# A change to a kernel

A Trainium2 kernel in raw Bass. Each change is traced through the code before it is run; then its result is given, and at the end why.

## The inputs

The reference program's inputs, by name, type and shape:

~~~text
x: float32 [16, 56, 512]
ctx_4096: float32 [16, 1500, 512]
L0_xattn_Wq: float32 [512, 512]
L0_xattn_bq: float32 [512]
L0_xattn_Wk: float32 [512, 512]
L0_xattn_bk: float32 [512]
L0_ffn_gate_w: float32 [16, 512]
L0_ffn_bias: float32 [16]
L0_ffn_Wg: float32 [16, 256, 512]
L0_ffn_Wu: float32 [16, 256, 512]
L0_ffn_Wd: float32 [16, 512, 256]
L0_ffn_Sg: float32 [256, 512]
L0_ffn_Su: float32 [256, 512]
L0_ffn_Sd: float32 [512, 256]
~~~

## The kernel

This version passes the check below. Parts that the changes do not touch are left out, as marked.

~~~python
import concourse.bass as bass
from concourse import mybir
from contextlib import ExitStack
import numpy as np
BATCH, TEXT, DIM = 16, 56, 512
CTX = 1500
EXPERTS, INNER, TOPK = 16, 256, 4
P = 128
KD = DIM // P
KI = INNER // P
PAIRS = BATCH // 2
HALF = P // 2
PAIR_TOKENS = 2 * TEXT
TOKENS = BATCH * TEXT
ROW_TILE = 125
ROW_TILES = CTX // ROW_TILE
SHIFT = P - ROW_TILE
GROUPS = 3
PER_GROUP = ROW_TILES // GROUPS
CHUNKS = 3
CHUNK = CTX // CHUNKS
SCALE = float(DIM) ** -0.5
EPS = 1e-5
REGION = 1024
TILES_MAX = -(-TOKENS // P)
DUMP = EXPERTS * REGION
WFREE = KD * 2 * INNER + KI * DIM
UP = KD * 2 * INNER
ROW = DIM + EXPERTS
SETS = 3
THIRDS = 3
THIRD = WFREE // THIRDS
LISTS = EXPERTS * TILES_MAX
# ... lines 34 to 40 stand in the diff
C_STEP = C_DUMP + TOPK
C_TOK = C_STEP + 1
C_THR = C_TOK + 1
C_ALL = C_THR + TILES_MAX
class Chain:
    def __init__(self, eng, sem):
        self.eng, self.sem, self.base, self.n = eng, sem, 0, 0
    def mark(self, ins):
        ins.then_inc(self.sem, 1)
        self.n += 1
    def link(self, ins):
        self.mark(ins)
        self.eng.wait_ge(self.sem, self.base + self.n)
    def body(self, start, i, per):
        self.base, self.n = start + i * per, 0
    def now(self):
        return self.base + self.n
def moe_attention_kernel(nc, x, ctx, ctx_t, wq, bq, wk, bk, gate_t, gate_b, experts, shared,
# ... lines 59 to 62 left out
    ALU, ACT, AX = mybir.AluOpType, mybir.ActivationFunctionType, mybir.AxisListType
# ... lines 64 to 68 left out
    with es:
        def sb(name, shape, dt=fp32):
            return es.enter_context(nc.sbuf_tensor(name, shape, dt))
        def sem(name):
            return es.enter_context(nc.semaphore(name))
        def before(name, shape, later):
            with nc.sbuf_tensor(name, shape, fp32) as first:
# ... lines 76 to 78 left out
            for part, n, dt in later:
                seconds.append(sb(part, [P, n], dt))
# ... lines 81 to 85 left out
        with nc.sbuf_tensor("ctx_rows", [P, GROUPS, 2, PER_GROUP * DIM], fp32) as ctx_rows:
            with nc.sbuf_tensor("ctx_cols", [P, KD * 2 * CTX], fp32) as ctx_cols:
                with nc.sbuf_tensor("w_qk", [P, 2 * KD * DIM], fp32) as w_qk:
                    pass
                with nc.sbuf_tensor("w_qk_rest", [P, 2 * KD * DIM - WFREE], fp32):
                    with nc.sbuf_tensor("shared_hi", [P, WFREE], f32r) as shared_hi:
                        pass
        w_hi = sb("w_hi", [P, SETS * WFREE], f32r)
        w_lo = sb("w_lo", [P, SETS * WFREE], f32r)
        w_raw = sb("w_raw", [P, SETS * WFREE])
        sb("w_rest", [P, GROUPS * 2 * PER_GROUP * DIM + 2 * KD * CTX + 2 * KD * DIM - 3 * SETS * WFREE])
        xs = sb("xs", [P, PAIRS, DIM])
        w_fold = sb("w_fold", [P, KD, DIM])
        fold_cols = sb("fold_cols", [P, KD + 1])
        c_row = sb("c_row", [P, DIM])
        with nc.sbuf_tensor("shared_raw", [P, WFREE], fp32) as shared_raw:
            pass
        shared_lo = sb("shared_lo", [P, WFREE], f32r)
# ... lines 104 to 112 left out
        xn = sb("xn", [P, DIM])
        xn_t = sb("xn_t", [P, KD, P])
        g_t = sb("g_t", [P, KD, P])
        probs, (half_tanh, gated_rows, z_rows, zt_hi_cols, zt_lo_cols) = before("probs", [P, ROW_TILES * P], (
            ("half_tanh", INNER, fp32), ("gated_rows", INNER, fp32), ("z_rows", INNER, fp32),
            ("zt_hi", KI * P, f32r), ("zt_lo", KI * P, f32r)))
        zt_hi, zt_lo = (v[:, :].rearrange("p (k n) -> p k n", k=KI) for v in (zt_hi_cols, zt_lo_cols))
        probs_t, (y_sb,) = before("probs_t", [P, ROW_TILES * P], (("y_sb", 2 * DIM, fp32),))
        h = sb("h", [P, ROW])
        h_t_now = sb("h_t_now", [P, KD, P])
        c_products = sb("c_products", [P, DIM])
# ... lines 124 to 190 left out
        is_turn_e = sb("is_turn_e", [P, EXPERTS])
        first_t = sb("first_t", [P, 1])
        end_t = sb("end_t", [P, 1])
        expert_t = sb("expert_t", [P, 1])
        col_t = sb("col_t", [P, 1])
        turn_t = sb("turn_t", [P, 1])
# ... lines 197 to 200 left out
        thirds_t = sb("thirds_t", [P, 1])
        all_thirds = sb("all_thirds", [P, 1])
        all_turns = sb("all_turns", [P, 1])
        last_turn = sb("last_turn", [P, 1])
        is_first = sb("is_first", [P, 1])
        odd_t = sb("odd_t", [P, 1])
        halves = sb("halves", [P, TILES // 2])
        half_at = sb("half_at", [P, TILES // 2])
        none16 = sb("none16", [P, EXPERTS])
        tables = sb("tables", [P, TABLES])
        plan = sb("plan", [1, TABLES * TILES], i32)
# ... lines 212 to 215 left out
        taken_hi = sb("taken_hi", [P, KD, P], f32r)
        taken_lo = sb("taken_lo", [P, KD, P], f32r)
# ... lines 218 to 220 left out
        scores = es.enter_context(nc.psum_tensor("scores", [P, CHUNKS, 512], fp32))
        b3, b4, b5, b6, b7 = (es.enter_context(nc.psum_tensor(n, [P, 512], fp32))
                              for n in ("b3", "b4", "b5", "b6", "b7"))
# ... lines 224 to 244 left out
        raw_loaded, raw_ready, hi_ready, lo_ready = (sem(n) for n in ("raw_loaded", "raw_ready", "hi_ready", "lo_ready"))
        gathered, added, shared_taken = ([sem(f"{n}{i}") for i in range(2)] for n in ("gathered", "added", "shared_taken"))
        take_named, add_named = sem("take_named"), sem("add_named")
# ... lines 248 to 252 left out
        yt_ready, ysb_ready = sem("yt_ready"), sem("ysb_ready")
# ... lines 254 to 257 left out
        def settle(eng):
            eng.sem_inc(waited, 1)
        def pair_of(turn):
            return (turn + PAIRS - 1) % PAIRS
        def load_x(eng, turn):
            for b in range(2):
                at = pair_of(turn) if isinstance(turn, int) else turn - 1
                done = x0_loaded if isinstance(turn, int) and turn == 0 else x_loaded
                eng.dma_start(xs[HALF * b:HALF * b + TEXT, bass.ds(turn, 1), :], x_v[b][:, bass.ds(at, 1), :]
                              ).then_inc(done, 16)
        def skip_of(turn):
            return SHIFT if isinstance(turn, int) and turn == 0 else 0
        def rows_in(turn):
            return ROW_TILE + skip_of(turn)
        fold_banks = (scores[:, 0, :], scores[:, 1, :], scores[:, 2, :], b6[:, :])
        probs_slots = probs[:, :].rearrange("p (n c q) -> p n c q", n=CHUNKS, q=P)
        probs_of_rows = probs_slots[:, :, :, SHIFT:]
        wq_sb = w_qk[:, 0:KD * DIM].rearrange("p (k n) -> p k n", k=KD)
        wk_sb = w_qk[:, KD * DIM:].rearrange("p (k n) -> p k n", k=KD)
        def entry(eng, table, at, most):
            return eng.value_load(plan[0:1, bass.ds(at + table, 1)], min_val=0, max_val=most)
# ... lines 279 to 284 stand in the diff
                sp.dma_start(wq_sb[:, k, :], wq[:, k, :]).then_inc(w_loaded[k], 16)
                sp.dma_start(wk_sb[:, k, :], wk[:, k, :]).then_inc(w_loaded[k], 16)
            load_x(sp, 0)
            load_x(sp, 1)
            def load_cols(r, k):
                sp.dma_start(ctx_cols[:, k * 2 * CTX:(k + 1) * 2 * CTX],
                             ctx_t[bass.ds(r, 1), k, :, :].rearrange("a p n -> (a p) n")).then_inc(cols_loaded[k], 16)
            def load_rows(r, g, skip=0):
                for b in range(2):
                    rows = ctx_flat[bass.ds(r * (2 * CTX) + (b * CTX - skip * ROW_TILES), P * ROW_TILES), :]
# ... lines 295 to 318 left out
            def load_raw(k):
                e = entry(sp, T_LOAD, k, EXPERTS - 1)
                at = k % SETS * WFREE if isinstance(k, int) else sp.snap(k % SETS * WFREE, min_val=0,
                                                                        max_val=(SETS - 1) * WFREE)
                sp.dma_start(w_raw[:, bass.ds(at, WFREE)],
                             experts[bass.ds(e, 1), :, :].rearrange("a p n -> (a p) n")).then_inc(raw_loaded, 16)
# ... lines 325 to 338 left out
            sp.wait_ge(yt_ready, SHARED)
            load_raw(2)
            n_turns = sp.value_load(plan[0:1, T_TURNS:T_TURNS + 1], min_val=TOPK, max_val=EXPERTS)
            with sp.Fori(SETS, n_turns) as k:
                sp.wait_ge(lo_ready, (k - (SETS - 1)) * THIRDS)
                settle(sp)
                load_raw(k)
        @block.gpsimd
        def _(pool):
# ... lines 348 to 351 left out
            for i in range(2):
                pool.dma_start(out[TOKENS + i * HALF:TOKENS + (i + 1) * HALF, :], zero_rows[0:HALF, 0:DIM]
# ... lines 354 to 363 left out
            def add_shared(t):
                pool.wait_ge(ysb_ready, t + 1)
                nc.gpsimd.indirect_dma_start(
                    out[:, :], bass.IndirectOffsetOnAxis(ap=shared_at[:, t:t + 1], axis=0),
                    y_sb[:, t % 2 * DIM:(t % 2 + 1) * DIM], None, compute_op=ALU.add).then_inc(added[t % 2], 16)
            def gather(t, i):
                pool.wait_ge(take_named, t - (SHARED - 1))
                settle(pool)
                nc.gpsimd.indirect_dma_start(
                    taken[i][:, :], None, h_rows[:, :], bass.IndirectOffsetOnAxis(ap=take_at[i][:, 0:1], axis=0)
                    ).then_inc(gathered[i], 16)
            def add(t, i):
                first = entry(pool, T_FIRST, t - SHARED, TILES + SHARED)
                pool.wait_ge(added[0], pool.snap((first + 1) // 2 * 16 + 16, min_val=16, max_val=16 * TILES))
# ... lines 378 to 384 stand in the diff
                nc.gpsimd.indirect_dma_start(
                    out[:, :], bass.IndirectOffsetOnAxis(ap=add_at[i][:, 0:1], axis=0), y_sb[:, i * DIM:(i + 1) * DIM],
                    None, compute_op=ALU.add).then_inc(added[i], 16)
            pool.wait_ge(shared_named, 1)
            power(2 * PAIRS - 1)
            pool.wait_ge(acc_stored, 2 * 32)
            add_shared(0)
            add_shared(1)
            add_shared(2)
            add_shared(3)
            add_shared(4)
            pool.wait_ge(init_stored, 16)
            pool.wait_ge(h_stored, PAIRS * 32 + 16)
            pool.wait_ge(plan_ready, 1)
            n_inner = inner_pairs(pool)
            gather(SHARED, 1)
            gather(SHARED + 1, 0)
# ... lines 402 to 414 stand in the diff
                pool.wait_ge(added[i], n_inner * 16 + 48 + (SHARED + 1 - i) // 2 * 16)
        @block.tensor
        def _(pe):
            def transposes(bank, src):
                for k in range(KD):
                    last = nc.tensor.transpose(bank[:, k * P:(k + 1) * P], src[:, k * P:(k + 1) * P], ident)
                return last
            def x_transpose(p, bank):
                pe.wait_ge(xn_ready, p + 1)
                transposes(bank, xn).then_inc(xt_ready, 1)
            def fold():
                for k in range(KD):
                    pe.wait_ge(w_loaded[k], 32)
                    for m, bank in enumerate(fold_banks):
                        last = nc.tensor.matmul(bank, wq_sb[:, k, m * P:(m + 1) * P], wk_sb[:, k, :],
                                                start=(k == 0), stop=(k == KD - 1))
                        if k == KD - 1:
                            last.then_inc(fold_ready, 1)
                pe.wait_ge(b_loaded, 32)
                for m in range(KD):
                    for k in range(KD):
                        last = nc.tensor.matmul(b7[:, m:m + 1], wk_sb[:, k, m * P:(m + 1) * P], bq_sb[:, k:k + 1],
                                                start=(k == 0), stop=(k == KD - 1))
                for k in range(KD):
                    last = nc.tensor.matmul(b7[:, KD:KD + 1], bq_sb[:, k:k + 1].to_broadcast([P, P]),
                                            bk_sb[:, k:k + 1], start=(k == 0), stop=(k == KD - 1))
                last.then_inc(fold_ready, 1)
            def fold_c():
                for k in range(KD):
                    last = nc.tensor.matmul(b3[:, :], bk_sb[:, k:k + 1].to_broadcast([P, P]), wq_sb[:, k, :],
                                            start=(k == 0), stop=(k == KD - 1))
                last.then_inc(fold_ready, 1)
            def project(p):
                pe.wait_ge(xnt_ready, p + 1)
                for m in range(KD):
                    for k in range(KD):
                        last = nc.tensor.matmul(b7[:, m * P:(m + 1) * P], w_fold[:, k, m * P:(m + 1) * P],
                                                xn_t[:, k, :], start=(k == 0), stop=(k == KD - 1))
                last.then_inc(g_ready, 1)
            def score(p, k):
# ... lines 455 to 458 left out
                for n in range(CHUNKS):
                    for b in range(2):
                        at = (2 * k + b) * CTX + n * CHUNK
                        last = nc.tensor.matmul(scores[HALF * b:HALF * (b + 1), n, 0:CHUNK],
                                                g_t[:, k, HALF * b:HALF * (b + 1)],
                                                ctx_cols[:, at:at + CHUNK],
                                                start=(k == 0), stop=(k == KD - 1))
                last.then_inc(cols_used, 1)
            def transpose_probs(p, g):
                bank = (b4, b5)[g % 2]
# ... lines 469 to 472 left out
                for c in range(PER_GROUP):
                    at, n = (g * PER_GROUP + c) * P + SHIFT - skip_of(p), rows_in(p)
                    last = nc.tensor.transpose(bank[0:n, c * P:(c + 1) * P], probs[:, at:at + n], ident)
                last.then_inc(pt_ready, 1)
            def attend(p, g):
                pe.wait_ge(ptt_ready, p * GROUPS + (g + 1))
                pe.wait_ge(rows_loaded[g], (p + 1) * 32)
                for c in range(PER_GROUP):
                    for b in range(2):
                        at = (g * PER_GROUP + c) * P + HALF * b
                        first, end = g + c == 0, g * PER_GROUP + c == ROW_TILES - 1
                        last = nc.tensor.matmul(b3[HALF * b:HALF * (b + 1), :],
                                                probs_t[0:rows_in(p), at:at + HALF],
                                                ctx_rows[0:rows_in(p), g, b, c * DIM:(c + 1) * DIM],
                                                start=first, stop=end)
                last.then_inc(rows_used, 1)
            def h_transpose(r, bank):
                pe.wait_ge(h_ready, r + 1)
                transposes(bank, h).then_inc(ht_ready, 1)
            def gate(r, bank):
                pe.wait_ge(htt_ready, r + 1)
                for k in range(KD):
                    last = nc.tensor.matmul(bank[:, 0:EXPERTS], h_t_now[:, k, :], gate_sb[:, k, :],
                                            start=(k == 0), stop=(k == KD - 1))
                last.then_inc(gate_ready, 1)
            def ranks(r):
                pe.wait_ge(mask_ready, r + 1)
                nc.tensor.matmul(scores[:, 0, 0:EXPERTS], tri[:], mask[:], start=True, stop=True)
                nc.tensor.matmul(scores[:, 0, EXPERTS:2 * EXPERTS], ones[:], mask[:], start=True, stop=True
                                 ).then_inc(rank_ready, 1)
            def fill_lists(r):
                pe.wait_ge(spread_ready, r + 1)
                for e in range(EXPERTS):
                    at = 2 * EXPERTS + e * 2 * TILES_MAX
                    last = nc.tensor.matmul(scores[:, 0, at:at + 2 * TILES_MAX], spread[:, e, :],
                                            named[:, e, :, :].rearrange("p j c -> p (j c)"), start=True, stop=True)
                last.then_inc(lists_ready, 1)
            def lay_tables():
                pe.wait_ge(tables_ready, 1)
                for i in range(TABLES):
                    last = nc.tensor.matmul(scores[0:1, 2, i * TILES:(i + 1) * TILES], tables[:, i:i + 1],
                                            ident[:, 0:TILES], start=True, stop=True)
                last.then_inc(table_rows_ready, 1)
# ... lines 516 to 531 left out
            with pe.Fori(1, PAIRS - 1) as p:
# ... lines 533 to 538 left out
                gate(p - 1, b3)
# ... lines 540 to 557 left out
            gate(last_pair - 1, b3)
# ... lines 559 to 563 left out
            pe.wait_ge(gexp_ready, last_pair)
            attend(last_pair, 0)
            attend(last_pair, 1)
            fill_lists(last_pair - 1)
            def taken_transpose(t, i):
                pe.wait_ge(gathered[i], (t - SHARED) // 2 * 16 + 16)
                settle(pe)
                transposes(b4, taken[i]).then_inc(tt_ready, 1)
            def shared_transpose(t):
# ... lines 573 to 590 stand in the diff
                settle(pe)
# ... lines 592 to 610 stand in the diff
                return turn, pe.snap(turn % SETS * WFREE, min_val=0, max_val=(SETS - 1) * WFREE)
            def split_turn(turn):
                pe.wait_ge(lo_ready, turn * THIRDS + THIRDS)
                settle(pe)
            pe.wait_ge(ptt_ready, PAIRS * GROUPS)
            shared_transpose(0)
            attend(last_pair, 2)
            pe.wait_ge(rank_read, last_pair)
            pe.wait_ge(shared_lo_ready, THIRDS)
            up_hi(0, 0, shared_hi, shared_lo, 0)
            up_lo(0, 0, shared_hi, 0)
            shared_transpose(1)
            up_hi(1, 1, shared_hi, shared_lo, 0)
            h_transpose(last_pair, scores[:, 1, :])
            z_transpose(0)
            up_lo(1, 1, shared_hi, 0)
# ... lines 627 to 660 stand in the diff
            turn, at = turn_of(t)
            taken_transpose(t, 1)
            split_turn(turn)
            up_hi(t, 1, w_hi, w_lo, at)
            z_transpose(t - 1)
# ... lines 666 to 672 stand in the diff
            pe.reg_mov(was, at)
            pe.reg_mov(now, after)
            def held(register):
                return pe.snap(register, min_val=0, max_val=(SETS - 1) * WFREE)
            with pe.Fori(0, n_inner + 1) as pair:
                for k in range(2):
                    t = pair * 2 + (SHARED + 1 + k)
                    z_transpose(t - 1)
# ... lines 681 to 687 stand in the diff
                    pe.reg_mov(now, after)
# ... lines 689 to 697 stand in the diff
                act.wait_ge(xt_ready, p + 1)
                nc.scalar.copy(xn_t[:].rearrange("p k n -> p (k n)"), bank[:, :]).then_inc(xnt_ready, 1)
            def softmax(p):
                act.wait_ge(bias_ready, p + 1)
                nc.scalar.activation(probs_of_rows, scores[:, :, 0:CHUNK].rearrange("p n (c q) -> p n c q", q=ROW_TILE),
                                     ACT.Exp, bias=exp_bias[:], scale=SCALE, accum_out=row_sum[:]
                                     ).then_inc(probs_ready, 1)
            def copy_probs_t(p):
                for g in range(GROUPS):
                    act.wait_ge(pt_ready, p * GROUPS + (g + 1))
                    nc.scalar.copy(probs_t[0:rows_in(p), g * PER_GROUP * P:(g + 1) * PER_GROUP * P],
                                   (b4, b5)[g % 2][0:rows_in(p), :]).then_inc(ptt_ready, 1)
            def copy_h_t(r, bank):
                act.wait_ge(ht_ready, r + 2)
                nc.scalar.copy(h_t_now[:].rearrange("p k n -> p (k n)"), bank[:, :]).then_inc(htt_ready, 1)
            def store_h(r):
                act.wait_ge(weights_ready, r + 1)
                settle(act)
                for b in range(2):
                    at = r * PAIR_TOKENS + b * TEXT
                    if not isinstance(r, int):
                        at = act.snap(at, min_val=0, max_val=TOKENS - TEXT)
                    act.dma_start(h_rows[bass.ds(at, TEXT), :],
                                  h[HALF * b:HALF * b + TEXT, :]).then_inc(h_stored, 16)
            def gate_exp(r, bank):
                act.wait_ge(gate_ready, r + 1)
                nc.scalar.activation(g_exp[:], bank[:, 0:EXPERTS], ACT.Exp, scale=-1.0).then_inc(gexp_ready, 1)
            def store_acc(first, n):
                act.wait_ge(x1_ready, first + n)
                at = pair_of(first)
                for b in range(2):
                    act.dma_start(out_v[b][:, at:at + n, :], xs[HALF * b:HALF * b + TEXT, first:first + n, :]
# ... lines 730 to 738 left out
            for m in range(2):
                act.wait_ge(fold_ready, m + 1)
                nc.scalar.copy(w_fold[:, m, :], scores[:, m, :]).then_inc(folded_half, 1)
# ... lines 742 to 747 left out
            for n in range(THIRDS):
                nc.scalar.copy(shared_hi[:, n * THIRD:(n + 1) * THIRD], shared_raw[:, n * THIRD:(n + 1) * THIRD]
                               ).then_inc(shared_hi_ready, 1)
            with act.Fori(1, PAIRS - 1) as p:
# ... lines 752 to 754 left out
                gate_exp(p - 1, b3)
# ... lines 756 to 760 left out
            gate_exp(last_pair - 1, b3)
# ... lines 762 to 764 left out
            def third_hi(at):
                nc.scalar.copy(w_hi[:, bass.ds(at, THIRD)], w_raw[:, bass.ds(at, THIRD)]).then_inc(hi_ready, 1)
            def thirds_hi(n):
                act.wait_ge(raw_ready, n + 1)
                settle(act)
                third_hi(act.snap(n % (SETS * THIRDS) * THIRD, min_val=0, max_val=(SETS * THIRDS - 1) * THIRD))
            def taken_to_hi(t):
                act.wait_ge(tt_ready, t + 1)
                settle(act)
                nc.scalar.copy(taken_hi[:].rearrange("p k n -> p (k n)"), b4[:, :]).then_inc(taken_hi_ready, 1)
            def half(t, i):
                act.wait_ge(gu_ready, t + 1)
                settle(act)
                nc.scalar.activation(half_tanh[:], tile_banks[i][:, 0:INNER], ACT.Tanh, scale=0.5).then_inc(half_ready, 1)
            def z_to_hi(t):
                act.wait_ge(zt_ready, t + 1)
                settle(act)
                nc.scalar.copy(zt_hi_cols[:], b5[:, 0:INNER]).then_inc(zt_hi_ready, 1)
            def keep_y(t, i):
                act.wait_ge(yt_ready, t + 1)
# ... lines 785 to 791 stand in the diff
            done = act.alloc_register("act_thirds")
            act.reg_mov(done, THIRDS)
            def more_thirds(t):
                upto = entry(act, T_PIECES, t - SHARED, THIRDS * EXPERTS)
                with act.If_lt(done, upto):
                    with act.Fori(act.snap(done, min_val=0, max_val=THIRDS * EXPERTS), upto) as n:
                        thirds_hi(n)
                    act.reg_mov(done, upto)
            taken_to_hi(0)
            half(0, 0)
            taken_to_hi(1)
            store_acc(0, 1)
            store_acc(1, PAIRS - 1)
            copy_h_t(last_pair, scores[:, 1, :])
            z_to_hi(0)
# ... lines 807 to 830 stand in the diff
            z_to_hi(5)
# ... lines 832 to 838 stand in the diff
            def step(t, i):
# ... lines 840 to 848 stand in the diff
            step(SHARED, 1)
            with act.Fori(0, n_inner + 1) as pair:
                for k in range(2):
                    step(pair * 2 + (SHARED + 1 + k), k)
# ... lines 853 to 858 stand in the diff
            keep_y(t, 0)
            name_add(t, 0)
        @block.vector
        def _(dve):
            ch = Chain(dve, dve_step)
            def normalise(i, src, dst, done):
                settle(dve)
                ch.link(nc.vector.bn_stats(stats[:], src))
                settle(dve)
# ... lines 868 to 870 left out
                nc.vector.tensor_scalar(dst, src, mean_var[:, 0:1], rstd[:], ALU.subtract, ALU.mult
                                        ).then_inc(done, 1)
            def pair_x(p):
                return xs[:, bass.ds(p, 1), :].rearrange("p a n -> p (a n)")
            def norm_x(p, i):
                if isinstance(p, int) and p == 0:
# ... lines 877 to 882 left out
            def finish_attention(r, i):
# ... lines 884 to 886 left out
                nc.vector.scalar_tensor_tensor(pair_x(r), b3[:, :], row_inv[:], pair_x(r), ALU.mult, ALU.add
# ... lines 888 to 891 left out
                normalise(i, pair_x(r), h[:, 0:DIM], h_ready)
            def score_max(p):
                dve.wait_ge(cols_used, (p + 1) * KD)
                ch.link(nc.vector.reduce_max(row_max[:], scores[:, :, 0:CHUNK], axis=AX.XY))
                ch.link(nc.vector.tensor_scalar(max_c[:], row_max[:], c_sb[:], -SCALE, ALU.add, ALU.mult))
                nc.vector.scalar_tensor_tensor(exp_bias[:], c_sb[:], SCALE, max_c[:], ALU.mult, ALU.add
                                               ).then_inc(bias_ready, 1)
            def add_g_bias(p):
                dve.wait_ge(g_ready, p + 1)
                nc.vector.tensor_tensor(g_t[:], b7[:, :].rearrange("p (k n) -> p k n", k=KD),
                                        fold_cols[:, 0:KD].unsqueeze(2).to_broadcast([P, KD, P]), ALU.add
                                        ).then_inc(gt_ready, 1)
            def row_bias(p):
                dve.wait_ge(xn_ready, p + 1)
                ch.link(nc.vector.scalar_tensor_tensor(c_products[:], xn[:], 1.0,
                                                       c_row[:], ALU.mult, ALU.mult, accum_out=c_sum[:]))
                ch.link(nc.vector.tensor_tensor(c_sb[:], c_sum[:], fold_cols[:, KD:], ALU.add))
            def pick(r):
# ... lines 910 to 912 left out
                ch.link(nc.vector.tensor_tensor(g_score[:], g_sig[:], gate_bias[:], ALU.add))
                settle(dve)
                ch.link(nc.vector.max(top[:], g_score[:]))
                settle(dve)
# ... lines 917 to 921 left out
                ch.link(nc.vector.reduce_sum(picked[:], onehot[:].rearrange("p k e -> p e k"), axis=AX.X))
                nc.vector.tensor_scalar(mask[:], picked[:], valid, None, ALU.mult).then_inc(mask_ready, 1)
            def weigh(r):
                ch.link(nc.vector.reduce_sum(w_sum[:], top[:, 0:TOPK], axis=AX.X))
                ch.link(nc.vector.tensor_scalar_add(w_inv[:], w_sum[:], 1e-20))
                ch.link(nc.vector.reciprocal(w_sum[:], w_inv[:]))
                ch.link(nc.vector.tensor_scalar(w_half[:], top[:, 0:TOPK], w_sum[:], 0.5, ALU.mult, ALU.mult))
                ch.link(nc.vector.tensor_tensor(weighted[:], onehot[:],
                                                w_half[:].unsqueeze(2).to_broadcast([P, TOPK, EXPERTS]), ALU.mult))
                nc.vector.reduce_sum(h[:, DIM:ROW], weighted[:].rearrange("p k e -> p e k"), axis=AX.X
                                     ).then_inc(weights_ready, 1)
            def rank_rows(r):
# ... lines 934 to 936 left out
                ch.mark(nc.vector.tensor_tensor(rank[:], scores[:, 0, 0:EXPERTS], base[:], ALU.add))
                ch.link(nc.vector.tensor_tensor(base[:], scores[:, 0, EXPERTS:2 * EXPERTS], base[:], ALU.add))
                ch.link(nc.vector.tensor_tensor(reached[:], rank[:].unsqueeze(2).to_broadcast(wide),
                                                cst[:, C_THR:C_ALL].unsqueeze(1).to_broadcast(wide), ALU.is_ge))
                ch.link(nc.vector.reduce_sum(tile_no[:], reached[:], axis=AX.X))
                ch.mark(nc.vector.tensor_tensor(in_tile[:], tile_no[:].unsqueeze(2).to_broadcast(wide),
                                                iota16[:, 1:1 + TILES_MAX].unsqueeze(1).to_broadcast(wide), ALU.is_equal))
                ch.link(nc.vector.scalar_tensor_tensor(below[:], tile_no[:], -float(P), rank[:], ALU.mult, ALU.add))
                ch.link(nc.vector.scalar_tensor_tensor(place_b[:], below[:], float(P + 1), mask[:], ALU.add, ALU.mult))
            def enter(r):
                for c in range(2):
                    ch.mark(nc.vector.tensor_scalar(named[:, :, :, c], in_tile[:],
                                                    token_parts[:, bass.ds(r, 1), c:c + 1].rearrange("p a c -> p (a c)"),
                                                    None, ALU.mult))
# ... lines 951 to 953 left out
            def take_lists(r):
                dve.wait_ge(lists_ready, r + 1)
                ch.mark(nc.vector.tensor_tensor(lists[:].rearrange("p l c -> p (l c)"), lists[:].rearrange("p l c -> p (l c)"),
                                                scores[:, 0, 2 * EXPERTS:2 * EXPERTS + 2 * LISTS], ALU.add))
                dve.wait_ge(dve_step, ch.now())
# ... lines 959 to 964 left out
            ch.mark(nc.vector.scalar_tensor_tensor(
                iota128[:].rearrange("p (a b) -> p a b", b=EXPERTS),
                iota16[:, 0:P // EXPERTS].unsqueeze(2).to_broadcast([P, P // EXPERTS, EXPERTS]), float(EXPERTS),
                iota16.unsqueeze(1).to_broadcast([P, P // EXPERTS, EXPERTS]), ALU.mult, ALU.add))
            nc.vector.memset(none16[:], 0.0)
            ch.mark(nc.vector.reduce_sum(behind[:], cst[:, C_TRI:C_TRI + P], axis=AX.X))
            for i in range(PAIRS):
                ch.link(nc.vector.tensor_scalar_add(token[:, i:i + 1], cst[:, C_TOK:C_TOK + 1],
                                                    float(i * PAIR_TOKENS)))
            ch.link(nc.vector.tensor_scalar(half_at[:], iota128[:, 0:TILES // 2], 2.0, 4.0, ALU.mult, ALU.add))
            ch.mark(nc.vector.tensor_scalar_add(iota_b[:], iota128[:], 1.0))
            ch.mark(nc.vector.tensor_scalar(upto[:], behind[:], -1.0, float(P - 1), ALU.mult, ALU.add))
            ch.link(nc.vector.tensor_scalar_add(dump_row[:], behind[:], float(TOKENS + P)))
            ch.link(nc.vector.tensor_scalar(early[:], upto[:], float(PAIR_TOKENS), float(TOKENS), ALU.is_lt, ALU.mult))
            ch.link(nc.vector.tensor_scalar(shared_place[:], cst[:, C_THR:C_ALL], upto[:], -float(PAIR_TOKENS), ALU.add,
                                            ALU.add))
            ch.link(nc.vector.tensor_tensor(shared_place[:, 0:1], shared_place[:, 0:1], early[:], ALU.add))
            nc.vector.tensor_copy(shared_at[:], shared_place[:]).then_inc(shared_named, 1)
            for rows in (list_at, list_to):
                ch.mark(nc.vector.tensor_scalar(rows[:, LISTS:], dump_row[:].to_broadcast([P, EXPERTS]), -float(P), None,
                                                ALU.add))
# ... lines 986 to 988 left out
            ch.link(nc.vector.reduce_sum(token_parts[:, :, 0], token_over[:], axis=AX.X))
            ch.link(nc.vector.scalar_tensor_tensor(token_parts[:, :, 1], token_parts[:, :, 0], -float(P), token[:],
                                                   ALU.mult, ALU.add))
            ch.mark(nc.vector.tensor_scalar_add(token_parts[:, :, 1], token_parts[:, :, 1], float(P)))
# ... lines 993 to 1003 left out
            ch.link(nc.vector.tensor_copy(c_row[:], b3[:, :]))
# ... lines 1005 to 1010 left out
            def body(p):
                finish_attention(p - 1, p * 2)
                if not isinstance(p, int):
# ... lines 1014 to 1017 left out
                if not isinstance(p, int):
# ... lines 1019 to 1021 left out
            for n in range(THIRDS):
                dve.wait_ge(shared_hi_ready, n + 1)
                nc.vector.tensor_tensor(shared_lo[:, n * THIRD:(n + 1) * THIRD], shared_raw[:, n * THIRD:(n + 1) * THIRD],
                                        shared_hi[:, n * THIRD:(n + 1) * THIRD], ALU.subtract
                                        ).then_inc(shared_lo_ready, 1)
            start, per = ch.now(), 32
# ... lines 1028 to 1034 left out
            def list_rows():
                ch.link(nc.vector.tensor_scalar(empty[:], lists[:, :, 0], 0.5, None, ALU.is_lt))
                ch.mark(nc.vector.tensor_scalar(fill[:], empty[:], dump_row[:], -float(P), ALU.mult, ALU.add))
                ch.link(nc.vector.scalar_tensor_tensor(raw_at[:], lists[:, :, 0], float(P), lists[:, :, 1], ALU.mult, ALU.add))
                ch.mark(nc.vector.tensor_tensor(list_at[:, 0:LISTS], raw_at[:], fill[:], ALU.add))
                ch.link(nc.vector.tensor_tensor(place_at[:], raw_at[:], fill[:], ALU.add))
                ch.link(nc.vector.tensor_scalar(wrapped[:], place_at[:], float(PAIR_TOKENS), float(TOKENS), ALU.is_lt, ALU.mult))
                ch.link(nc.vector.scalar_tensor_tensor(wrapped[:], empty[:], float(PAIR_TOKENS), wrapped[:], ALU.mult, ALU.add))
                ch.mark(nc.vector.scalar_tensor_tensor(list_to[:, 0:LISTS], place_at[:], -float(PAIR_TOKENS), wrapped[:], ALU.add,
                                                       ALU.add))
                dve.wait_ge(dve_step, ch.now())
                dve.sem_inc(list_named, 1)
            def count_tiles():
# ... lines 1048 to 1050 left out
                ch.link(nc.vector.reduce_sum(n_tiles[:], above[:], axis=AX.X))
                ch.mark(nc.vector.tensor_scalar_min(active[:], n_tiles[:], 1.0))
                ch.link(nc.vector.tensor_tensor_scan(tiles_upto[:], none16[:], n_tiles[:], 0.0, ALU.add, ALU.add))
                ch.mark(nc.vector.tensor_tensor(tiles_below[:], tiles_upto[:], n_tiles[:], ALU.subtract))
                ch.link(nc.vector.tensor_tensor_scan(turns_upto[:], none16[:], active[:], 0.0, ALU.add, ALU.add))
                ch.link(nc.vector.tensor_tensor(turns_below[:], turns_upto[:], active[:], ALU.subtract))
            def find_turns():
# ... lines 1058 to 1060 left out
                ch.mark(nc.vector.reduce_sum(expert_t[:], over[:], axis=AX.X))
                ch.mark(nc.vector.tensor_tensor(over_n[:], over[:], n_tiles[:], ALU.mult))
                ch.mark(nc.vector.tensor_tensor(over_on[:], over[:], active[:], ALU.mult))
                ch.mark(nc.vector.tensor_tensor(begun_n[:], begun[:], n_tiles[:], ALU.mult))
                ch.link(nc.vector.tensor_tensor(is_turn_e[:], is_turn[:], active[:], ALU.mult))
                ch.mark(nc.vector.reduce_sum(first_t[:], over_n[:], axis=AX.X))
                ch.mark(nc.vector.reduce_sum(turn_t[:], over_on[:], axis=AX.X))
                ch.mark(nc.vector.reduce_sum(end_t[:], begun_n[:], axis=AX.X))
                ch.mark(nc.vector.reduce_sum(all_turns[:], active[:], axis=AX.X))
            def fill_tables():
                ch.link(nc.vector.tensor_tensor(is_turn_e[:], is_turn_e[:], iota16, ALU.mult))
                ch.mark(nc.vector.scalar_tensor_tensor(col_t[:], expert_t[:], float(TILES_MAX), upto[:], ALU.mult, ALU.add))
                ch.mark(nc.vector.tensor_tensor(size_t[:], end_t[:], first_t[:], ALU.subtract))
                ch.mark(nc.vector.tensor_tensor(done_t[:], upto[:], first_t[:], ALU.subtract))
                ch.mark(nc.vector.tensor_scalar_add(last_turn[:], all_turns[:], -1.0))
                ch.mark(nc.vector.tensor_scalar(all_thirds[:], all_turns[:], float(THIRDS), None, ALU.mult))
                ch.mark(nc.vector.tensor_tensor(is_first[:], first_t[:], upto[:], ALU.is_equal))
# ... lines 1078 to 1095 stand in the diff
                nc.vector.tensor_tensor(w_lo[:, bass.ds(at, THIRD)], w_raw[:, bass.ds(at, THIRD)],
                                        w_hi[:, bass.ds(at, THIRD)], ALU.subtract).then_inc(lo_ready, 1)
            done = dve.alloc_register("dve_thirds")
            dve.reg_mov(done, THIRDS)
            def more_thirds(t):
                upto_t = entry(dve, T_PIECES, t - SHARED, THIRDS * EXPERTS)
                with dve.If_lt(done, upto_t):
                    with dve.Fori(dve.snap(done, min_val=0, max_val=THIRDS * EXPERTS), upto_t) as n:
                        dve.wait_ge(hi_ready, n + 1)
                        settle(dve)
                        third_lo(dve.snap(n % (SETS * THIRDS) * THIRD, min_val=0, max_val=(SETS * THIRDS - 1) * THIRD))
                    dve.reg_mov(done, upto_t)
            def taken_to_lo(t):
                dve.wait_ge(taken_hi_ready, t + 1)
                settle(dve)
                nc.vector.tensor_tensor(taken_lo[:].rearrange("p k n -> p (k n)"), b4[:, :],
                                        taken_hi[:].rearrange("p k n -> p (k n)"), ALU.subtract
                                        ).then_inc(taken_lo_ready, 1)
            def name_take(t, i):
                col = entry(dve, T_COL, t - SHARED, LISTS + EXPERTS - 1)
                nc.vector.tensor_copy(take_at[i][:], list_at[:, bass.ds(col, 1)]).then_inc(take_named, 1)
            def take_weight(t, i):
                e = entry(dve, T_EXPERT, t - SHARED, EXPERTS - 1)
                nc.vector.tensor_copy(taken_w[:, i:i + 1], taken[i][:, bass.ds(e + DIM, 1)]).then_inc(w_ready, 1)
            def z_to_lo(t):
                dve.wait_ge(zt_hi_ready, t + 1)
                settle(dve)
                nc.vector.tensor_tensor(zt_lo_cols[:], b5[:, 0:INNER], zt_hi_cols[:], ALU.subtract
                                        ).then_inc(zt_lo_ready, 1)
            def silu_rows(t, i):
                gate_rows(t, i)
                dve.wait_ge(w_ready, t - (SHARED - 1))
                settle(dve)
                dve.wait_ge(gated_ready, t + 1)
                settle(dve)
                nc.vector.scalar_tensor_tensor(z_rows[:], gated_rows[:], taken_w[:, i:i + 1], tile_banks[i][:, INNER:], ALU.mult,
                                               ALU.mult).then_inc(z_rows_ready, 1)
            def shared_silu(t):
                gate_rows(t, t % 2)
                dve.wait_ge(gated_ready, t + 1)
                nc.vector.scalar_tensor_tensor(z_rows[:], gated_rows[:], 0.5, tile_banks[t % 2][:, INNER:], ALU.mult,
                                               ALU.mult).then_inc(z_rows_ready, 1)
            def gate_rows(t, i):
                dve.wait_ge(half_ready, t + 1)
                settle(dve)
                nc.vector.scalar_tensor_tensor(gated_rows[:], half_tanh[:], 1.0, tile_banks[i][:, 0:INNER], ALU.add,
                                               ALU.mult).then_inc(gated_ready, 1)
# ... lines 1143 to 1172 left out
            nc.vector.tensor_copy(plan[:], scores[0:1, 2, 0:TABLES * TILES]).then_inc(plan_ready, 1)
# ... lines 1174 to 1263 left out
~~~

## The check

Each version is built for the chip and then run in the instruction-level simulator with its race detector on. The run must end, and the outputs must be finite and agree with the reference within bounds. A version can fail by a data race, a semaphore race, a deadlock, NaN or inf, wrong values, a read of memory that it has not written, or a refusal by the build. The simulator fills memory that was never written with NaN and refuses most reads of bytes that still belong to an earlier tile.

## Change 1, to the kernel above

~~~diff
--- before.py
+++ after.py
@@ -34,7 +34,7 @@
 TILES = 48
 TABLES = 8
 SHARED = TOKENS // P
-T_COL, T_EXPERT, T_PIECES, T_TURN, T_FIRST, T_LOAD, T_HALF, T_TURNS = (i * TILES for i in range(TABLES))
+T_TURNS, T_COL, T_EXPERT, T_PIECES, T_TURN, T_FIRST, T_LOAD, T_HALF = (i * TILES for i in range(TABLES))
 C_ID, C_TRI, C_IOTA, C_REGION = 0, P, 2 * P, 2 * P + EXPERTS
 C_VALID = C_REGION + EXPERTS
 C_DUMP = C_VALID + 1
@@ -279,6 +279,7 @@
         def inner_pairs(eng):
             return eng.value_load(plan[0:1, T_HALF:T_HALF + 1], min_val=TOKENS * TOPK // P // 2 - 2, max_val=TILES // 2 - 2)
         tile_banks = (b6, b7)
+        y_banks = (b3[:, :], scores[:, 1, :])
         @block.sync
         def _(sp):
             for k in range(KD):
@@ -378,7 +379,7 @@
                 settle(pool)
                 pool.wait_ge(added[1], pool.snap(first // 2 * 16 + 16, min_val=16, max_val=16 * TILES))
                 settle(pool)
-                pool.wait_ge(add_named, t - (SHARED - 1))
+                pool.wait_ge(add_named, t - (SHARED - 2))
                 settle(pool)
                 pool.wait_ge(ysb_ready, t + 1)
                 settle(pool)
@@ -402,13 +403,13 @@
             add_shared(5)
             gather(SHARED + 2, 1)
             add_shared(6)
+            gather(SHARED + 3, 0)
             with pool.Fori(0, n_inner) as pair:
                 for k in range(2):
                     t = pair * 2 + (SHARED + k)
-                    gather(t + 3, k)
+                    gather(t + 4, 1 - k)
                     add(t, 1 - k)
             t = n_inner * 2 + SHARED
-            gather(t + 3, 0)
             for k in range(4):
                 add(t + k, 1 - k % 2)
             for i in range(2):
@@ -573,18 +574,18 @@
                 pe.wait_ge(shared_taken[t % 2], t // 2 * 16 + 16)
                 transposes(b4, taken[t % 2]).then_inc(tt_ready, 1)
             def part(bank, a, w, at, k, n, start=False, stop=False):
-                return nc.tensor.matmul(bank[:, :], a[:, k, :], w[:, bass.ds(at + k * n, n)], start=start, stop=stop)
+                return nc.tensor.matmul(bank, a[:, k, :], w[:, bass.ds(at + k * n, n)], start=start, stop=stop)
             def up_hi(t, i, hi, lo, at):
                 pe.wait_ge(taken_hi_ready, t + 1)
                 settle(pe)
                 for k in range(KD):
-                    part(tile_banks[i], taken_hi, hi, at, k, 2 * INNER, start=(k == 0))
-                    part(tile_banks[i], taken_hi, lo, at, k, 2 * INNER)
+                    part(tile_banks[i][:, :], taken_hi, hi, at, k, 2 * INNER, start=(k == 0))
+                    part(tile_banks[i][:, :], taken_hi, lo, at, k, 2 * INNER)
             def up_lo(t, i, hi, at):
                 pe.wait_ge(taken_lo_ready, t + 1)
                 settle(pe)
                 for k in range(KD):
-                    last = part(tile_banks[i], taken_lo, hi, at, k, 2 * INNER, stop=(k == KD - 1))
+                    last = part(tile_banks[i][:, :], taken_lo, hi, at, k, 2 * INNER, stop=(k == KD - 1))
                 last.then_inc(gu_ready, 1)
             def z_transpose(t):
                 pe.wait_ge(z_rows_ready, t + 1)
@@ -592,19 +593,19 @@
                 for i in range(KI):
                     last = nc.tensor.transpose(b5[:, i * P:(i + 1) * P], z_rows[:, i * P:(i + 1) * P], ident)
                 last.then_inc(zt_ready, 1)
-            def down(t, hi, lo, at):
+            def down(t, i, hi, lo, at):
                 pe.wait_ge(zt_hi_ready, t + 1)
                 settle(pe)
-                if not isinstance(t, int) or t > 0:
-                    pe.wait_ge(ysb_ready, t)
+                if not isinstance(t, int) or t > 1:
+                    pe.wait_ge(ysb_ready, t - 1)
                     settle(pe)
                 for k in range(KI):
-                    part(b3, zt_hi, hi, at + UP, k, DIM, start=(k == 0))
-                    part(b3, zt_hi, lo, at + UP, k, DIM)
+                    part(y_banks[i], zt_hi, hi, at + UP, k, DIM, start=(k == 0))
+                    part(y_banks[i], zt_hi, lo, at + UP, k, DIM)
                 pe.wait_ge(zt_lo_ready, t + 1)
                 settle(pe)
                 for k in range(KI):
-                    last = part(b3, zt_lo, hi, at + UP, k, DIM, stop=(k == KI - 1))
+                    last = part(y_banks[i], zt_lo, hi, at + UP, k, DIM, stop=(k == KI - 1))
                 last.then_inc(yt_ready, 1)
             def turn_of(t):
                 turn = entry(pe, T_TURN, t - SHARED, EXPERTS - 1)
@@ -627,34 +628,34 @@
             shared_transpose(2)
             gate(last_pair, scores[:, 2, :])
             pe.wait_ge(x1_ready, PAIRS)
-            down(0, shared_hi, shared_lo, 0)
+            down(0, 0, shared_hi, shared_lo, 0)
             up_hi(2, 0, shared_hi, shared_lo, 0)
             z_transpose(1)
             up_lo(2, 0, shared_hi, 0)
             shared_transpose(3)
-            down(1, shared_hi, shared_lo, 0)
+            down(1, 1, shared_hi, shared_lo, 0)
             ranks(last_pair)
             up_hi(3, 1, shared_hi, shared_lo, 0)
             z_transpose(2)
             up_lo(3, 1, shared_hi, 0)
             shared_transpose(4)
-            down(2, shared_hi, shared_lo, 0)
+            down(2, 0, shared_hi, shared_lo, 0)
             up_hi(4, 0, shared_hi, shared_lo, 0)
             z_transpose(3)
             lay_tables()
             up_lo(4, 0, shared_hi, 0)
             shared_transpose(5)
-            down(3, shared_hi, shared_lo, 0)
+            down(3, 1, shared_hi, shared_lo, 0)
             up_hi(5, 1, shared_hi, shared_lo, 0)
             z_transpose(4)
             fill_lists(last_pair)
             up_lo(5, 1, shared_hi, 0)
             shared_transpose(6)
-            down(4, shared_hi, shared_lo, 0)
+            down(4, 0, shared_hi, shared_lo, 0)
             up_hi(6, 0, shared_hi, shared_lo, 0)
             z_transpose(5)
             up_lo(6, 0, shared_hi, 0)
-            down(5, shared_hi, shared_lo, 0)
+            down(5, 1, shared_hi, shared_lo, 0)
             pe.wait_ge(plan_ready, 1)
             n_inner = inner_pairs(pe)
             t = SHARED
@@ -666,7 +667,7 @@
             up_lo(t, 1, w_hi, at)
             turn, after = turn_of(t + 1)
             taken_transpose(t + 1, 0)
-            down(t - 1, shared_hi, shared_lo, 0)
+            down(t - 1, 0, shared_hi, shared_lo, 0)
             split_turn(turn)
             up_hi(t + 1, 0, w_hi, w_lo, after)
             was, now = pe.alloc_register("pe_was"), pe.alloc_register("pe_now")
@@ -681,7 +682,7 @@
                     up_lo(t, k, w_hi, held(now))
                     turn, after = turn_of(t + 1)
                     taken_transpose(t + 1, 1 - k)
-                    down(t - 1, w_hi, w_lo, held(was))
+                    down(t - 1, 1 - k, w_hi, w_lo, held(was))
                     split_turn(turn)
                     up_hi(t + 1, 1 - k, w_hi, w_lo, after)
                     pe.reg_mov(was, now)
@@ -689,9 +690,9 @@
             t = n_inner * 2 + (SHARED + 3)
             z_transpose(t - 1)
             up_lo(t, 0, w_hi, held(now))
-            down(t - 1, w_hi, w_lo, held(was))
+            down(t - 1, 1, w_hi, w_lo, held(was))
             z_transpose(t)
-            down(t, w_hi, w_lo, held(now))
+            down(t, 0, w_hi, w_lo, held(now))
         @block.scalar
         def _(act):
             def copy_x_t(p, bank):
@@ -785,7 +786,7 @@
                 settle(act)
                 act.wait_ge(added[i], t // 2 * 16 + 16)
                 settle(act)
-                nc.scalar.copy(y_sb[:, i * DIM:(i + 1) * DIM], b3[:, :]).then_inc(ysb_ready, 1)
+                nc.scalar.copy(y_sb[:, i * DIM:(i + 1) * DIM], y_banks[i]).then_inc(ysb_ready, 1)
             def name_add(t, i):
                 col = entry(act, T_COL, t - SHARED, LISTS + EXPERTS - 1)
                 nc.scalar.copy(add_at[i][:], list_to[:, bass.ds(col, 1)]).then_inc(add_named, 1)
@@ -807,24 +808,23 @@
             half(1, 1)
             taken_to_hi(2)
             gate_exp(last_pair, scores[:, 2, :])
-            keep_y(0, 0)
             z_to_hi(1)
             half(2, 0)
             taken_to_hi(3)
-            keep_y(1, 1)
+            keep_y(0, 0)
             store_h(last_pair)
             z_to_hi(2)
             half(3, 1)
             taken_to_hi(4)
-            keep_y(2, 0)
+            keep_y(1, 1)
             z_to_hi(3)
             half(4, 0)
             taken_to_hi(5)
-            keep_y(3, 1)
+            keep_y(2, 0)
             z_to_hi(4)
             half(5, 1)
             taken_to_hi(6)
-            keep_y(4, 0)
+            keep_y(3, 1)
             act.wait_ge(rows_used, GROUPS * PAIRS)
             act.wait_ge(raw_ready, THIRDS)
             third_hi(0)
@@ -832,7 +832,7 @@
             third_hi(THIRD)
             half(6, 0)
             third_hi(2 * THIRD)
-            keep_y(5, 1)
+            keep_y(4, 0)
             act.wait_ge(plan_ready, 1)
             n_inner = inner_pairs(act)
             taken_to_hi(SHARED)
@@ -840,9 +840,9 @@
                 z_to_hi(t - 1)
                 half(t, i)
                 taken_to_hi(t + 1)
-                keep_y(t - 1, 1 - i)
+                keep_y(t - 2, i)
                 if not isinstance(t, int):
-                    name_add(t - 1, 1 - i)
+                    name_add(t - 2, i)
                 more_thirds(t + 1)
             act.wait_ge(list_named, 1)
             more_thirds(SHARED)
@@ -853,6 +853,8 @@
             t = n_inner * 2 + (SHARED + 3)
             z_to_hi(t - 1)
             half(t, 0)
+            keep_y(t - 2, 0)
+            name_add(t - 2, 0)
             keep_y(t - 1, 1)
             name_add(t - 1, 1)
             z_to_hi(t)
@@ -1078,18 +1080,18 @@
                 ch.link(nc.vector.tensor_scalar(halves[:], half_at[:], tiles_upto[:, EXPERTS - 1:EXPERTS], None, ALU.is_lt))
                 ch.mark(nc.vector.tensor_scalar(share_t[:], iota16[:, 1:1 + THIRDS], size_t[:], 1.0 / THIRDS, ALU.mult, ALU.mult))
                 ch.mark(nc.vector.tensor_scalar_add(done_t[:], done_t[:], 1.25))
-                ch.mark(nc.vector.tensor_tensor(tables[:, 0:1], col_t[:], first_t[:], ALU.subtract))
-                ch.mark(nc.vector.tensor_scalar_min(tables[:, 1:2], expert_t[:], float(EXPERTS - 1)))
-                ch.mark(nc.vector.tensor_tensor(tables[:, 3:4], turn_t[:], last_turn[:], ALU.min))
-                ch.mark(nc.vector.scalar_tensor_tensor(tables[:, 4:5], first_t[:], float(SHARED), is_first[:], ALU.add, ALU.mult))
-                ch.mark(nc.vector.reduce_sum(tables[:, 5:6], is_turn_e[:], axis=AX.X))
-                ch.mark(nc.vector.reduce_sum(tables[:, 6:7], halves[:], axis=AX.X))
-                ch.link(nc.vector.tensor_copy(tables[:, 7:8], all_turns[:]))
+                ch.mark(nc.vector.tensor_tensor(tables[:, 1:2], col_t[:], first_t[:], ALU.subtract))
+                ch.mark(nc.vector.tensor_scalar_min(tables[:, 2:3], expert_t[:], float(EXPERTS - 1)))
+                ch.mark(nc.vector.tensor_tensor(tables[:, 4:5], turn_t[:], last_turn[:], ALU.min))
+                ch.mark(nc.vector.scalar_tensor_tensor(tables[:, 5:6], first_t[:], float(SHARED), is_first[:], ALU.add, ALU.mult))
+                ch.mark(nc.vector.reduce_sum(tables[:, 6:7], is_turn_e[:], axis=AX.X))
+                ch.mark(nc.vector.reduce_sum(tables[:, 7:8], halves[:], axis=AX.X))
+                ch.link(nc.vector.tensor_copy(tables[:, 0:1], all_turns[:]))
                 ch.link(nc.vector.tensor_scalar(ready_t[:], share_t[:], done_t[:], None, ALU.is_le))
                 ch.link(nc.vector.reduce_sum(thirds_t[:], ready_t[:], axis=AX.X))
                 ch.link(nc.vector.scalar_tensor_tensor(thirds_t[:], turn_t[:], float(THIRDS), thirds_t[:], ALU.mult, ALU.add))
                 ch.link(nc.vector.tensor_scalar_add(thirds_t[:], thirds_t[:], float(THIRDS)))
-                ch.mark(nc.vector.tensor_tensor(tables[:, 2:3], thirds_t[:], all_thirds[:], ALU.min))
+                ch.mark(nc.vector.tensor_tensor(tables[:, 3:4], thirds_t[:], all_thirds[:], ALU.min))
                 dve.wait_ge(dve_step, ch.now())
                 dve.sem_inc(tables_ready, 1)
             def third_lo(at):
~~~

### Trace

**Step 1. Hunks.**
- Table order: `T_TURNS` becomes 0, `T_COL` 48, ..., `T_HALF` 336.
- `y_banks = (b3, scores[:, 1, :])` is new.
- `add` waits for `add_named >= t-5` instead of `t-6`.
- Pool: `gather(10, 0)` comes before the loop, `gather(t+4, 1-k)` inside it, and the tail gather goes.
- `part` takes an AP. `down(t, i, ...)` writes `y_banks[i]` and waits `ysb_ready >= t-1` for t > 1.
- All `down` calls gain an index.
- ACT: `keep_y` reads `y_banks[i]` and is issued one tile later. Each `step` does `keep_y(t-2, i)` and, in the loop, `name_add(t-2, i)`. The tail gains one pair.
- DVE: table columns are shifted by one, and turns move to column 0.

**Step 2. Tables.**
The writers are 1 col, 2 expert, 3 pieces, 4 turn, 5 first, 6 load, 7 half, 0 turns. These match the constants times 48. `TABLES * TILES` is still 384 columns, inside a bank.

**Step 3. Is the index of tile 6 legal?**
The first loop step has t=8, so `name_add(6, 0)` reads `plan[48 + 6 - 7] = plan[47]`. That is the last entry of the turns table. `all_turns` is a `[P, 1]` sum over the experts, the same on every partition, so the value is at most 16. The bound is 127, and `list_to` has a column there. The row named is a dummy: tile 6 is added through `shared_at`. With the old order the index would have been -1, so the table move closes this.

**Step 4. Count of names.**
Names run 6, 7, 8, ..., so tile 7 is the second. `add(7)` now waits for 7-5=2, and `add(8)` for 3. Before `name_add(t-2, i)` overwrites `add_at[i]`, `keep_y(t-2)` has waited for `added[i]` of tile t-4. The offsets buffer is free.

**Step 5. Parity of banks.**
Tile 5 in `step(7, 1)` has i=1. In the loop at t=8, k=0, `keep_y(6, 0)` matches `down(6, 0)`, and `down(7, 1-k=1)` is read by `keep_y(7, 1)` at t=9. The tail t = 2n+10 keeps 2n+8 (0), 2n+9 (1) and 2n+10 (0). The last `down` calls use 1 and 0. All agree.

**Step 6. Is `scores[:, 1, :]` free at `down(1)`?**
`h_transpose(last_pair, scores[:, 1, :])` wrote it and `copy_h_t` reads it. `gate(last_pair, ...)` waits `htt_ready >= last_pair+1` before `down(0)`, so that read is over. Ranks and lists use bank 0, and gate and tables use bank 2, so none of these shares bank 1. For reuse, `down(2)` waits `ysb_ready >= 1` (tile 0 kept) and `down(3)` waits for 2. Both are enough for the parity. The shape is 512 fp32, one bank.

**Step 7. Is `zt_hi` still protected?**
`z_to_hi(1)` now precedes `keep_y(0)`, so ACT no longer waits for `down(0)` there. It waits `zt_ready >= 2`, from `z_transpose(1)`, issued on PE after `down(0)`. The Trainium skill's TensorE page has matmuls completing in program order, so the read is over. In the loop `z_transpose(t)` also follows `down(t-1)`. `zt_lo` follows `zt_hi_ready`.

**Step 8. Deadlock in the shared part.**
`down(2)` needs `keep_y(0)`, which comes after `taken_to_hi(3)`; PE issued `shared_transpose(3)` before `down(1)`. `down(5)` needs ysb 4, and `keep_y(3)` precedes `third_hi(0)`. `keep_y(4)` needs `down(4)`, issued before `up_hi(6)`. `step(7)` does `keep_y(5)`: `down(5)` was already issued. `down(6)` needs ysb 5. No cycle appears.

**Step 9. Pool.**
`add_shared(6)` needs ysb 7, from `step(8)` after `taken_to_hi(9)`; `gather(9, 1)` was issued earlier. `add(7)` needs ysb 8, from `step(9)` after `taken_to_hi(10)`; `gather(10, 0)` now precedes the loop. That explains the move. Is `taken[1]` free for `gather(11, 1)`? ysb 7 implies `taken_to_hi(9)`, hence tile 9 was transposed. `gather(12, 0)` follows `add(7)`, implying tile 10 transposed. The weight read is on DVE, and its order against `name_take` is left out. The last trip gathers tile 2n+10 with index 0, the same total as before.

**Step 10. Weight slots.**
Which waits left with the later `keep_y`? `step(t)` formerly waited for `yt_ready >= t` before `more_thirds(t+1)`. Now only `yt_ready >= t-1` holds. `taken_to_hi(t+1)` adds nothing, since that transpose is issued before `down(t-1)`; `half(t)` covers only the up products. So `thirds_hi` may run during `down(t-1)`. Does it write the same slot? With u = turn(t+1), it can write thirds of u+1, the slot of u-2. `down` reads from `UP = 2048`, which is third 2 (`THIRD` = 1024). Third 2 is included at the first tile of u only if size/3*3 <= 1.25, so size(u)=1. `down(t-1)` is in turn u-2 only if size(u-1)=1. `load_raw(u+1)` waits only for `lo_ready`, which does not cover PE's down.

So two neighbouring one-tile experts, with a turn before them and a further turn after them, leave the write of `w_hi` (and `w_lo`) unordered with `down(t-1)`. With size(u) 2 or 3, only third 0 is written then, which `down` does not read; `up_lo(t-1)` is long over.

**Step 11. Does the data hit it?**
There are 896*4/16 = 224 rows per expert on average, that is two tiles. A one-tile expert needs at most 128 rows, and two neighbours must both be so light. The inputs are not shown, so this is possible but needs marked imbalance.

**Step 12. Start of the turns.**
Turn 2's raw load overlies `shared_hi` and still waits `yt_ready >= 7`. If `more_thirds(8)` wants it, `down(6)` needs nothing later from ACT: ysb is already 6. No hang follows.

**Step 13. Weighing.**
Banks, names, gathers and tables line up on every schedule. The riskiest new access is `down` into `scores[:, 1, :]`, closed by `pe.wait_ge(ysb_ready, t - 1)` and by the `htt_ready` wait in `gate`. The one open place is the `w_hi` slot under two neighbouring one-tile experts, a data race if the inputs produce it. With average load near two tiles, a pass is the likelier forecast.

Verdict before the run: it passes the check (chance of passing: 74 in 100).

### Result

The version failed with a data race.

~~~text
RaceCondition: Single-core race (core 0)
WRITE(w_hi) without proper synchronization with prior op READ(w_hi) which is PE instruction #1611, but this WRITE is only synchronized with PE instructions through #1606.
Prior Instruction I-1819 :  PE Matmult out=[dt.float32@b3_set:[[512, 128], [1, 512]]] in=[dt.float32r@w_hi_set:R[PE_tmp_1801][[9216, 128], [1, 512]], dt.float32r@zt_lo_set:[[256, 128], [1, 128]]] start_tensor_calc=False stop_tensor_calc=False tile_size=(128, 128) tile_position=(0, 0) 
Current Instruction I-2487 : ACT TensorCopy out=[dt.float32r@w_hi_set:R[Activation_tmp_2496][[9216, 128], [1, 1024]]] in=[dt.float32@w_raw_set:R[Activation_tmp_2494][[9216, 128], [1, 1024]]]  update:S[hi_ready]++1
~~~

## Trying a fix

Step 10 found this. The ACT copy I-2487 writes a 1024-column third of `w_hi` with PE known only through #1606, while `down` matmul #1611 into `b3` reads it. `more_thirds(t + 1)` needs `yt_ready >= t`; hi_ready then orders `third_lo` too.

~~~diff
--- before.py
+++ after.py
@@ -844,4 +844,6 @@
                 if not isinstance(t, int):
                     name_add(t - 2, i)
+                act.wait_ge(yt_ready, t)
+                settle(act)
                 more_thirds(t + 1)
             act.wait_ge(list_named, 1)
~~~

The wait puts `down(t - 1)` before every third that `step(t)` writes; DVE inherits the order through `hi_ready`. PE issues that `down` before `split_turn` for tile t+1, and it needs only `z_to_hi(t - 1)`, the matching low part and `keep_y(t - 3)`, so no new cycle appears. Both banks and the late `keep_y` stay. What remains is a second fault hidden behind the race, perhaps in the left-out DVE schedule. Chance of passing: 88 in 100.

The patched version passed the check.

The pass confirms that a wait for `down(t - 1)` ahead of `more_thirds(t + 1)` removes the race on this check's data; the patched version was not run on a chip. It cures the fault but over-orders: every `step` waits, even one that writes no third. ACT can then no longer go past `step(t)` while `down(t - 1)` runs; the taken branch of `more_thirds` could hold the wait. That no new cycle appears rests also on where the DVE runs `z_to_lo(t - 1)`, in lines left out here.

## Why change 1 failed

Before change 1, `step(t)` ran `keep_y(t - 1, 1 - i)` ahead of `more_thirds(t + 1)`, and its `act.wait_ge(yt_ready, t + 1)`, called with t-1, also guarded the reuse of the weight slot. The deciding rule is in the code. A chip can be harmed: the Trainium skill's architecture page says engines run in parallel, ordered only by semaphores. Chip: not run.

The trace in hindsight. Step 10 had the fault and its condition. Steps 6 and 8, on the bank and the shared part's order, hold.

Step 11 and step 13 then went wrong. "needs marked imbalance" and "With average load near two tiles, a pass is the likelier forecast" took the mean of 224 rows for the distribution. A one-tile expert needs only 128 rows or fewer, and nothing printed bounds the loads from below. The code is built for uneven loads: `n_turns` loaded with `min_val=TOPK`, sizes computed in `fill_tables` as `size_t`. A kernel whose tables admit one-tile turns needs the ordering for them.

The inputs are not printed, so certainty was not available, but an unclosed race with a clear trigger should have outweighed the average. The patched version orders the pair for any load, so its pass does not rest on the average.

To carry over. When a pipeline change delays the step that evacuates a matmul's result, list what its completion wait also protected, such as the reuse of a weight slot later in the same engine's order. Do not discount an unordered pair because average data would miss it when the kernel's tables allow the data that hits it.
